# A change to a kernel

A Trainium2 kernel in raw Bass. Each change is traced through the code before it is run; then its result is given, and at the end why.

## The inputs

From the reference program:

~~~python
kernel_name = 'mk_adaln_d1_jaxref_r4_b8a0bd'
~~~

The reference program's inputs, by name, type and shape:

~~~text
L0_attn_hidden_states: float32 [32, 512, 256]
L0_attn_Wq: float32 [256, 256]
L0_attn_bq: float32 [256]
L0_attn_Wk: float32 [256, 256]
L0_attn_bk: float32 [256]
L0_attn_Wv: float32 [256, 256]
L0_attn_bv: float32 [256]
L0_attn_Wo: float32 [256, 256]
L0_attn_bo: float32 [256]
L0_attn_rel_bias: float32 [32, 16]
L0_ffn_w_gate: float32 [704, 256]
L0_ffn_w_up: float32 [704, 256]
L0_ffn_w_down: float32 [256, 704]
L0_c: float32 [32, 256]
L0_wmod: float32 [256, 1536]
~~~

## The kernel

This version passes the check below. Parts that the changes do not touch are left out, as marked.

~~~python
from contextlib import ExitStack
from functools import lru_cache
import numpy as np
import concourse.bass as bass
from concourse import mybir
F32 = mybir.dt.float32
F32R = mybir.dt.float32r
BF16 = mybir.dt.bfloat16
F16 = mybir.dt.float16
I32 = mybir.dt.int32
ALU = mybir.AluOpType
ACT = mybir.ActivationFunctionType
AX = mybir.AxisListType
P = 128
B, S, D = 32, 512, 256
H, HD = 16, 16
FF = 704
NT = S // P
DT = D // P
FT = -(-FF // P)
FR = FF - (FT - 1) * P
BLK = 16
BUCKETS, MAX_DIST = 32, 64
HALF = 64
# ... lines 25 to 36 left out
RING_S, RING_M = 2, 3
G4 = 4
C_ID, C_JLO, C_JHI, C_J2, C_IND, C_E, C_S0, C_S31, C_M = 0, 128, 256, 384, 512, 1024, 1536, 1664, 1792
C_W = C_M + 2 * NU + 4
def bucket_of(d):
    rp = max(d, 0)
# ... lines 43 to 52 left out
        for part in range(2):
# ... lines 54 to 57 left out
    for part in range(3):
# ... lines 59 to 72 left out
class Steps:
    def __init__(self, sem, names):
        self.sem, self.names = sem, names.split()
    def value(self, unit, name):
        return unit * len(self.names) + (self.names.index(name) + 1)
# ... lines 78 to 81 left out
def wait(eng, sem, value):
    if not (isinstance(value, int) and value <= 0):
        eng.wait_ge(sem, value)
def after(eng, steps, unit, name):
    wait(eng, steps.sem, steps.value(unit, name))
# ... lines 87 to 93 left out
JOBS = job_table()
# ... lines 95 to 118 left out
class Iteration:
# ... lines 120 to 129 left out
    def has_tile(self, s, lag):
        return self.steady or 0 <= NT * (self.n - 1) + s // 4 - 1 - lag < B * NT
    def tile(self, s, lag):
        return self.n * NT + (s // 4 - 1 - lag - NT)
    def half(self, shift):
# ... lines 135 to 137 left out
    def job(self, s, kind):
        at = [(t, k) for t, _, k in JOBS].index((s, kind))
# ... lines 140 to 144 left out
    def two_before(self, s, kind):
        at = [(t, k) for t, _, k in JOBS].index((s, kind))
# ... lines 147 to 149 left out
        past = [(m, t, k) for m in range(self.n - 2, self.n + 1) for i, (t, _, k) in enumerate(JOBS)
                if (m < self.n or i < at) and m >= FIRST and has_job(k, m, t)]
# ... lines 152 to 160 left out
def build(nc, x, wq, wk, wv, wo, bq, bk, bv, bo, rel, wg, wu, wd, c_t, wmod, cst, rows_dram, band_dram, parts_dram, out):
    with ExitStack() as ctx:
        def sb(name, shape, dt=F32):
            return ctx.enter_context(nc.sbuf_tensor(name, shape, dt))
        def sem(name):
# ... lines 166 to 172 stand in the diff
        values = sb("values", [P, 2, NT, H * VW + 32 - VW])
# ... lines 174 to 180 stand in the diff
        mod_col = sb("mod_col", [P, 4])
        band_t = sb("band_t", [P, H, P], F16)
        band_m = sb("band_m", [P, H, 3 * HALF], F16)
# ... lines 184 to 190 stand in the diff
        v_bias = sb("v_bias", [P, D])
        neg_half, eps = sb("neg_half", [P, NT]), sb("eps", [P, NT])
        wait_pad = sb("wait_pad", [P, 1])
# ... lines 194 to 203 stand in the diff
        xq_h, xq_l = sb("xq_h", [P, DT, P], F32R), sb("xq_l", [P, DT, P], F32R)
        tanh = sb("tanh", [P, 2, CHUNK])
# ... lines 206 to 212 stand in the diff
        ps_o = ctx.enter_context(nc.psum_tensor("ps_o", [P, S], F32))
        ps_x = ctx.enter_context(nc.psum_tensor("ps_x", [P, 2, S], F32))
        loaded, loaded2 = sem("weights_loaded"), sem("rows_loaded")
        setup_stored = sem("setup_stored")
        su_pe, su_act, su_dve, su_pool = sem("setup_pe"), sem("setup_act"), sem("setup_dve"), sem("setup_pool")
        x_loaded = sem("x_loaded")
        xres_loaded = [sem(f"xres_loaded_{t}") for t in range(NT)]
# ... lines 220 to 222 left out
        max_placed = [sem("max_placed_0"), sem("max_placed_1")]
        stored = [sem(f"stored_{t}") for t in range(NT)]
        scores_ready, exp_done, pv_done = sem("scores_ready"), sem("exp_done"), sem("pv_done")
# ... lines 226 to 228 left out
        a_dve = Steps(sem("a_dve"), "st0 st1 st2 st3 ag0 ag1 ag2 ag3 xh0 xh1 xh2 xh3")
        a_pool = Steps(sem("a_pool"), "eps rstd col")
        a_act = Steps(sem("a_act"), "h0a h0b h1a h1b p0 hi0 p1 hi1 p2 hi2 p3 hi3")
        mid_act = Steps(sem("mid_act"), "mid")
        rest_pool, low_pool = Steps(sem("rest_pool"), "rest"), Steps(sem("low_pool"), "low")
        v_dve = Steps(sem("v_dve"), "v0 v1")
        m_act = Steps(sem("m_act"), "rows")
        o_dve = Steps(sem("o_dve"), "recip ctx")
        f1_act = Steps(sem("f1_act"), "ctxT")
        f1_dve = Steps(sem("f1_dve"), "ctxl ga res st ag xh amax scale inv exp magic add sub")
        f1_pool = Steps(sem("f1_pool"), "xplus eps rstd mul add xn q")
# ... lines 240 to 246 stand in the diff
            if kind in TILEWISE:
# ... lines 248 to 254 stand in the diff
            if kind[0] == "x":
                return a_act, b, ("h0b", "h1b")[int(kind[2])]
            if kind[0] == "p":
# ... lines 258 to 260 left out
            if kind[0] == "m":
                return m_act, 2 * b + int(kind[1]), "rows"
            return o_dve, 4 * b + (s // 4 + 3) % 4, "ctx"
        raw = k_rows[0][:].rearrange("p h s -> p (h s)").bitcast(F32)
# ... lines 265 to 271 stand in the diff
        rel_sb = csb[0:BUCKETS, 2304:2304 + H]
        bo_sb = csb[0:B, 2560:2560 + D]
        mod = proj[:].rearrange("p a s -> p (a s)")[0:B, :]
        mod2 = x_in[:].rearrange("p t d -> p (t d)")[0:B, :]
        mrow = context[:].rearrange("p a t d -> p (a t d)")[0:B, 0:5 * D].rearrange("p (a d) -> p a d", a=5)
        mtmp = context[:].rearrange("p a t d -> p (a t d)")[0:B, 5 * D:8 * D].rearrange("p (a d) -> p a d", a=3)
# ... lines 278 to 284 stand in the diff
            "p (h u) -> p h u", h=H) for i in range(5)]
# ... lines 286 to 291 stand in the diff
            width = FF - n0
            return w[:, kt, 2 * n0 + op * width:2 * n0 + (op + 1) * width].rearrange("p (c n) -> p c n", c=1)
        def from_bank(job, w):
            return setup_a[:, job % 3, 0:w].rearrange("p (c n) -> p c n", c=2 if w > CHUNK else 1)
        x_v = x.rearrange("b (t p) d -> p b t d", p=P)
# ... lines 297 to 300 left out
        def _(sp):
            def load(dst, src):
                sp.dma_start(dst, src).then_inc(loaded, 16)
# ... lines 304 to 313 left out
            sp.wait_ge(su_pool, 1)
            for i, w in enumerate((wg, wu)):
                at = i * FT * D
# ... lines 317 to 320 left out
            sp.wait_ge(su_dve, SD["mrow"])
            sp.dma_start(rows_dram, mrow).then_inc(setup_stored, 16)
            sp.wait_ge(su_act, SA["band"])
            sp.dma_start(band_dram, band_sb).then_inc(setup_stored, 16)
            sp.wait_ge(setup_stored, 32)
            sp.wait_ge(su_pe, SP_["wT"])
            vec = band_dram
            for half in range(2):
                sp.dma_start(hank1[HALF * half:HALF * (half + 1)],
                             bass.AP(vec.tensor, vec.offset, [[1, HALF], [S, H], [1, P]])).then_inc(loaded2, 16)
            sp.dma_start(hank2, bass.AP(vec.tensor, vec.offset + 3 * HALF,
                                        [[1, P], [S, H], [1, 3 * HALF]])).then_inc(loaded2, 16)
            sp.wait_ge(su_dve, SD["end"])
            sp.wait_ge(su_act, SA["end"])
            def load_x(b):
                after(sp, a_act, b - 1, "h1b")
                sp.dma_start(x_in[:], x_v[:, bass.ds(b, 1), :, :].rearrange("p b t d -> p (b t) d")).then_inc(x_loaded, 16)
# ... lines 338 to 342 left out
            def replicate(it, half):
                wait(sp, scores_ready, 64 * it.n + 32 * (half + 1))
                for op, dst in ((0, q_rows[it.par]), (1, k_rows[it.par])):
                    wait(sp, parts_stored[2 * half + op], 16 * (it.n + 3))
                    src = parts_dram[it.par, half, op].rearrange("(h d) c n -> c d h n", d=HD)
                    for term, part in enumerate((TERMS_Q, TERMS_K)[op]):
                        sp.dma_start(dst[16 * term:16 * term + 16, 8 * half:8 * half + 8, :],
                                     src[part]).then_inc(replicated[half], 16)
            def emit(whole):
                it = whole
                n, par = it.n, it.par
                for s in range(16):
                    it = whole.fresh(sp, s)
                    n = it.n
                    if s in (10, 14) and it.has(2):
                        for p in ((0, 1) if s == 10 else (2, 3)):
                            after(sp, low_pool, 4 * (n + 2) + p, "low")
                            wait(sp, replicated[p // 2], 16 * N_REP * (n + 1))
                            sp.dma_start(parts_dram[par, p // 2, p % 2], parts[:, p % 2]).then_inc(parts_stored[p], 16)
                    if s == 11 and it.has(2):
                        replicate(it, 0)
                    if s == 0 and it.has(2):
                        load_x(n + 2)
                    if s == 12 and it.has(0):
# ... lines 367 to 374 stand in the diff
                        shift = 1 - half
                        if it.has(shift):
# ... lines 377 to 383 stand in the diff
                        sp.dma_start(out_v[:, bass.ds(it.tile(s, 2), 1), :].rearrange("p b d -> p (b d)"),
                                     x_mid[:, tt, :]).then_inc(stored[tt], 16)
                if it.has(2):
                    replicate(it, 1)
            iterations(sp, emit)
            for done in stored:
                sp.wait_ge(done, 16 * B)
        @block.tensor
        def _(pe):
            mm, tr = nc.tensor.matmul, nc.tensor.transpose
            pe.wait_ge(loaded, N_LOAD)
            pe.wait_ge(su_dve, SD["silu"])
            for n in range(3):
                for t in range(DT):
# ... lines 398 to 402 left out
            mm(setup_b[:, 1, H:2 * H], csb[0:BUCKETS, C_S31:C_S31 + P], rel_sb, start=True, stop=True).then_inc(su_pe, 1)
            pe.wait_ge(su_act, SA["ident"])
            pe.wait_ge(su_dve, SD["mrow"])
# ... lines 406 to 410 left out
            job = 0
            for op in range(2):
                for kt in range(DT):
                    for nts in (range(4), range(4, FT)):
                        if job >= 3:
                            pe.wait_ge(su_act, SA["w"] + job - 2)
                            pe.wait_ge(su_dve, SD["lo"] + job - 2)
                        for k, nt in enumerate(nts):
                            at = (op * FT + nt) * D + kt * P
                            m = tr(setup_a[:, job % 3, k * P:(k + 1) * P], raw[:, at:at + P], ident[:])
                        m.then_inc(su_pe, 1)
                        job += 1
# ... lines 423 to 429 stand in the diff
                m.then_inc(su_pe, 1)
                job += 1
            pe.wait_ge(su_dve, SD["end"])
            pe.wait_ge(su_act, SA["end"])
            pe.wait_ge(su_pool, SO["end"])
            def scores(it, s, j):
                h, kb = G4 * (s // 4) + j, s % 4
                at = 4 * s + j
                bank = at % RING_S
                if s % 8 == 0 and j == 0:
                    wait(pe, max_placed[s // 8], 16 * (it.n + 1))
                wait(pe, exp_done, it.n * 64 + ring_freed(at, RING_S))
                qr, kr = q_rows[it.par], k_rows[it.par]
                k0 = kb * P
# ... lines 444 to 448 left out
            def maxima(it, s, j):
# ... lines 450 to 454 left out
                if h % 8 == 0 and j == 0:
                    wait(pe, replicated[h // 8], 16 * N_REP * (b + 1))
                wait(pe, max_done, b * 64 + ring_freed(4 * h + j, RING_M))
                mm(ps_m[:, bank, :], q_rows[par][0:ROW_MAX, h, j * P:(j + 1) * P], k_rows[par][0:ROW_MAX, h, :],
                   start=True, stop=False)
                k0, c0 = (0, HALF) if j == 0 else (j * P - HALF, 0)
                mm(ps_m[:, bank, k0:j * P + P], rev[:, 2, :], band_m[:, h, c0:], start=False,
                   stop=True).then_inc(mscores_ready, 1)
            def weigh(it, s):
# ... lines 464 to 468 left out
                g, kb = u // 4, u % 4
                wait(pe, exp_done, prev * 64 + 4 * (u + 1))
                if u == 0:
                    after(pe, v_dve, prev, "v1")
                if kb == 0:
                    wait(pe, sum_copied, prev * 4 + g)
# ... lines 475 to 486 stand in the diff
                    return
                number, bank = it.job(s, kind)
                before = it.two_before(s, kind)
# ... lines 490 to 493 left out
                tile = it.tile(s, {"ctxT": 0, "wo": 0, "hT0": 2, "hT1": 2, "down": 2}.get(kind, 1))
                t = (s // 4 + 7 - {"ctxT": 0, "wo": 0, "hT0": 2, "hT1": 2, "down": 2}.get(kind, 1)) % NT
                if kind in ("xT0", "xT1"):
                    half = int(kind[2])
                    after(pe, a_dve, n + 2, f"xh{2 * half + 1}")
                    for k in range(2):
                        for dt in range(DT):
                            m = tr(ps[:, (k * DT + dt) * P:(k * DT + dt + 1) * P],
                                   x_in[:, 2 * half + k, dt * P:(dt + 1) * P], ident[:])
                elif kind[0] == "p":
                    p = int(kind[1])
                    w, half = (w_q, w_k)[p % 2], p // 2
# ... lines 506 to 516 left out
                elif kind in ("m0", "m1"):
                    half = int(kind[1])
                    shift = 1 - half
                    wait(pe, max_done, (n + shift) * 64 + 32 * (half + 1))
                    m = tr(ps[0:32, 0:P], neg_max[:, (par + shift) % 2, 32 * half:32 * half + 32], ident[:])
                elif kind == "oT":
                    g = (s // 4 + 3) % 4
                    wait(pe, sum_copied, (n if s >= 4 else n - 1) * 4 + g + 1)
                    for k in range(NT):
                        m = tr(ps[:, k * P:(k + 1) * P], o_t[:, k * P:(k + 1) * P], ident[:])
                elif kind == "ctxT":
# ... lines 528 to 530 left out
                    for dt in range(DT):
                        m = tr(ps[:, dt * P:(dt + 1) * P], context[:, bpar, t, dt * P:(dt + 1) * P], ident[:])
                elif kind == "wo":
                    after(pe, f1_dve, tile, "ctxl")
                    m = product(ps[:, 0:D], (ctx_h, ctx_l), (w_o_h, w_o_l))
                elif kind == "xqT":
                    after(pe, f1_pool, tile, "q")
                    for dt in range(DT):
                        m = tr(ps[:, dt * P:(dt + 1) * P], ffn_in[:, dt * P:(dt + 1) * P], ident[:])
# ... lines 540 to 546 stand in the diff
                        m = tr(ps[:, k * P:(k + 1) * P], hidden[:, t % 2, k * P:(k + 1) * P], ident[:])
                elif kind == "hT1":
                    after(pe, f3_pool, tile, "q")
# ... lines 550 to 559 stand in the diff
                for s in range(16):
                    it = whole.fresh(pe, s)
                    n = it.n
                    for j in range(4):
# ... lines 564 to 568 left out
                        for slot, pos, kind in JOBS:
                            if (slot, pos) == (s, j):
                                job(it, s, kind)
            iterations(pe, emit)
        @block.scalar
        def _(act):
            A = nc.scalar.activation
            act.wait_ge(loaded, N_LOAD)
            A(c_th, c_sb, ACT.Tanh, scale=0.5).then_inc(su_act, 1)
            A(ident[:], csb[:, C_ID:C_ID + P], ACT.Copy).then_inc(su_act, 1)
            act.wait_ge(su_pe, SP_["mod"])
            A(mod[:, 0:2 * S], setup_a[0:B, 0:2, :].rearrange("p a s -> p (a s)"), ACT.Copy).then_inc(su_act, 1)
            A(mod2[:, 0:S], setup_a[0:B, 2, :], ACT.Copy).then_inc(su_act, 1)
            act.wait_ge(su_pe, SP_["rel"])
            A(band_sb, setup_b[0:H, 0, :], ACT.Copy).then_inc(su_act, 1)
            A(c031, setup_b[:, 1, 0:2 * H], ACT.Copy).then_inc(su_act, 1)
            act.wait_ge(su_pe, SP_["modT"])
            A(mod_cols[:].rearrange("p b c -> p c b"), ps_x[:, 0, 0:4 * B].rearrange("p (c b) -> p c b", c=4),
              ACT.Copy).then_inc(su_act, 1)
            job = 0
            for op in range(2):
                for kt in range(DT):
                    for n0, w in ((0, 4 * P), (4 * P, FF - 4 * P)):
                        act.wait_ge(su_pe, SP_["modT"] + job + 1)
                        A(gate_up(w_gu_h, kt, op, n0), from_bank(job, w), ACT.Copy).then_inc(su_act, 1)
                        job += 1
# ... lines 595 to 601 stand in the diff
            def read_job(it, s, kind):
                number, bank = it.job(s, kind)
                act.wait_ge(job_ready, number + 1)
                return ps_x[:, bank, :]
            def emit(whole):
                it = whole
                n, par = it.n, it.par
                for s in range(16):
# ... lines 610 to 612 left out
                    for j in range(4):
                        if it.has(0):
                            e = n * 64 + (4 * s + j)
# ... lines 616 to 622 stand in the diff
                            if it.steady or 0 <= ob < B:
                                wait(act, pv_done, ob * 16 + 4 * (og + 1))
                                after(act, o_dve, ob * 4 + og - 1, "ctx")
                                A(o_t[:], ps_o[:], ACT.Copy).then_inc(sum_copied, 1)
                        if (s, j) in MID_AT and it.has(2):
                            p = MID_AT.index((s, j))
                            after(act, rest_pool, 4 * (n + 2) + p, "rest")
                            A(parts[:, p % 2, 1, :], proj[:, p % 2, :], ACT.Copy).then_inc(mid_act.sem, 1)
                        for slot, pos, kind in JOBS:
                            if (slot, pos) != (s, j) or not it.has_job(s, kind):
                                continue
                            if kind in ("xT0", "xT1"):
                                half = int(kind[2])
                                ps = read_job(it, s, kind)
# ... lines 637 to 639 left out
                                src = ps.rearrange("p (k t q) -> p k t q", k=2, t=DT)
                                for dt in range(DT):
                                    i = A(h_t[:, dt, 2 * half * P:(2 * half + 2) * P].rearrange("p (k q) -> p k q", k=2),
                                          src[:, :, dt, :], ACT.Identity, scale=mod_col[:, dt:dt + 1],
                                          bias=mod_col[:, 2 + dt:3 + dt]).then_inc(a_act.sem, 1)
                            elif kind[0] == "p":
                                p = int(kind[1])
                                ps = read_job(it, s, kind)
                                after(act, low_pool, 4 * (n + 2) + p - 2, "low")
                                wait(act, parts_stored[(p + 2) % 4], 16 * (n + 2 + p // 2))
                                for o in (proj[:, p % 2, :], parts[:, p % 2, 0, :]):
                                    A(o, ps, ACT.Identity, scale=1.0 if p % 2 else 0.25,
                                      bias=(b_q, b_k)[p % 2][:, p // 2:p // 2 + 1]).then_inc(a_act.sem, 1)
                            elif kind in ("m0", "m1"):
# ... lines 654 to 661 stand in the diff
                                i = A(ctx_h[:].rearrange("p a q -> p (a q)"), ps[:, 0:D], ACT.Copy).then_inc(f1_act.sem, 1)
                            elif kind == "xqT":
                                ps = read_job(it, s, kind)
                                after(act, f2_dve, it.tile(s, 2), "h2")
                                i = A(xq_h[:].rearrange("p a q -> p (a q)"), ps[:, 0:D], ACT.Copy).then_inc(f2_act.sem, 1)
                            elif kind[0] == "g":
                                c = int(kind[1])
                                ps = read_job(it, s, kind)
                                if c == 0:
                                    after(act, f2_dve, it.tile(s, 2), "h2")
                                if c == 2:
                                    after(act, f2_dve, it.tile(s, 1), "h0")
                                w = CHUNKS[c][1]
                                A(tanh[:, c % 2, 0:w], ps[:, 0:w], ACT.Tanh, scale=0.5).then_inc(f2_act.sem, 1)
# ... lines 676 to 686 stand in the diff
            v = nc.vector
            done = [0]
            def step(instr):
                done[0] += 1
                instr.then_inc(su_dve, 1)
                dve.wait_ge(su_dve, done[0])
            def mark(name):
                assert SD[name] == done[0], (name, done[0])
            dve.wait_ge(loaded, N_LOAD)
            dve.wait_ge(su_act, 1)
            step(v.scalar_tensor_tensor(c_th, c_th, 1.0, c_sb, ALU.add, ALU.mult))
            step(v.tensor_scalar(c_th, c_th, 0.5, None, ALU.mult))
            mark("silu")
            step(v.tensor_scalar(b_q[:], b_q[:], 0.25, None, ALU.mult))
            dve.wait_ge(su_act, SA["mod"])
# ... lines 702 to 732 left out
            dve.wait_ge(su_act, SA["rel"])
# ... lines 734 to 745 left out
            step(v.tensor_scalar(kc[3][CR], kcb[CR, 0], sel[0], sel[3], ALU.mult, ALU.add))
            step(v.scalar_tensor_tensor(kc[3][CR], kcb[CR, 1], sel[1], kc[3][CR], ALU.mult, ALU.add))
            step(v.scalar_tensor_tensor(kc[3][CR], kc[2][CR], sel[2], kc[3][CR], ALU.mult, ALU.add))
            ind = csb[CR, C_IND:C_IND + S]
            step(v.tensor_copy(x_in[CR].rearrange("p t d -> p (t d)")[:, 0:S], ind))
            ind = x_in[CR].rearrange("p t d -> p (t d)")[:, 0:S]
            step(v.tensor_copy(w_o_h[:], w_o_raw))
            step(v.tensor_tensor(w_o_l[:], w_o_raw, w_o_h[:].bitcast(F32), ALU.subtract))
            mark("lo")
            job = 0
            for op in range(2):
                for kt in range(DT):
                    for n0, w in ((0, 4 * P), (4 * P, FF - 4 * P)):
                        dve.wait_ge(su_act, SA["w"] + job + 1)
# ... lines 760 to 765 stand in the diff
            step(v.tensor_tensor(band_t[HALF:P], hank1[HALF:P], band_t[HALF:P], ALU.subtract))
            step(v.tensor_copy(band_m[:], hank2))
            step(v.memset(band_m[HALF:P, :, 2 * HALF:3 * HALF], 0.0))
            step(v.memset(band_m[0:HALF, :, 0:HALF], 0.0))
            for i in range(2):
                step(v.tensor_copy(k_rows[i][CR].rearrange("p h (u k) -> p h u k", k=HALF),
                                   kc[3][CR].unsqueeze(3).broadcast_to([P - ROWS_QK, H, NU, HALF])))
                step(v.tensor_copy(q_rows[i][CR], ind.unsqueeze(1).broadcast_to([P - ROWS_QK, H, S])))
            mark("end")
            dve.wait_ge(su_act, SA["end"])
            dve.wait_ge(su_pool, SO["end"])
            def read_job(it, s, kind):
                number, bank = it.job(s, kind)
                dve.wait_ge(job_ready, number + 1)
                return ps_x[:, bank, :]
            def blocks(ap):
                return ap.rearrange("p (a b) -> p a b", b=BLK)
            def reduce_max(it, s, j):
# ... lines 784 to 787 left out
                wait(dve, mscores_ready, b * 64 + (4 * h + j + 1))
# ... lines 789 to 792 left out
            def layer_norm_1(it, s, j):
                unit = it.n + 2
                if (s, j) in LN1_STATS:
                    t = LN1_STATS.index((s, j))
                    if t == 0:
                        wait(dve, x_loaded, 16 * (unit + 1))
# ... lines 799 to 806 left out
                if s == 4 and j in (2, 3):
                    for t in (2 * j - 4, 2 * j - 3):
                        v.tensor_scalar(x_in[:, t, :], x_in[:, t, :], mean_var[:, t, 0:1], rstd[:, t:t + 1],
                                        ALU.subtract, ALU.mult).then_inc(a_dve.sem, 1)
# ... lines 811 to 817 left out
            def normalize_context(it, s):
                og = (s // 4 + 3) % 4
                ob, opar = (it.n, it.par) if s >= 4 else (it.n - 1, 1 - it.par)
                unit = ob * 4 + og
# ... lines 822 to 832 left out
            def magic(steps, u, power, value):
                v.tensor_scalar(power.bitcast(I32), value.bitcast(I32), EXPONENT, None,
                                ALU.bitwise_and).then_inc(steps.sem, 1)
                after(dve, steps, u, "exp")
                v.tensor_scalar(power, power, 1.0, MAGIC, ALU.max, ALU.mult).then_inc(steps.sem, 1)
            def block_scales(steps, u, scale, inv, value):
                v.tensor_reduce(scale, blocks(value), AX.X, ALU.max, apply_absolute_value=True).then_inc(steps.sem, 1)
                after(dve, steps, u, "amax")
                v.tensor_scalar(scale, scale, 1.0 / 6.0, 1e-12, ALU.mult, ALU.max).then_inc(steps.sem, 1)
                after(dve, steps, u, "scale")
                v.reciprocal(inv, scale).then_inc(steps.sem, 1)
            def low_of(it, s, kind, by_act, by_dve, u, high, low):
                ps = read_job(it, s, kind)
# ... lines 846 to 851 stand in the diff
                t = (s // 4 + 7) % NT
# ... lines 853 to 863 stand in the diff
                if at == (1, 1):
                    after(dve, f1_dve, u, "res")
                    v.bn_stats(stats2[:], x_mid[:, t, :]).then_inc(f1_dve.sem, 1)
                    after(dve, f1_dve, u, "st")
                    v.memset(wait_pad[:], 0.0)
                    v.bn_aggr(mean_var2[:], stats2[:]).then_inc(f1_dve.sem, 1)
                if at == (1, 2):
                    after(dve, f1_pool, u, "rstd")
                    if it.has_job(s - 1, "xqT"):
                        wait(dve, job_ready, it.job(s - 1, "xqT")[0] + 1)
                    v.tensor_scalar(ffn_in[:], x_mid[:, t, :], mean_var2[:, 0:1], rstd2[:],
                                    ALU.subtract, ALU.mult).then_inc(f1_dve.sem, 1)
                if at == (2, 1):
                    after(dve, f1_pool, u, "add")
                    block_scales(f1_dve, u, scale2[:], inv2[:], ffn_in[:])
                if at == (2, 2):
# ... lines 880 to 882 left out
                    v.tensor_tensor(ffn_in[:], ffn_in[:], exp2[:], ALU.add).then_inc(f1_dve.sem, 1)
                if at == (2, 3):
                    after(dve, f1_dve, u, "add")
                    v.tensor_tensor(ffn_in[:], ffn_in[:], exp2[:], ALU.subtract).then_inc(f1_dve.sem, 1)
            def silu_times_up(it, job_slot, c):
# ... lines 888 to 892 left out
                v.scalar_tensor_tensor(tanh[:, c % 2, 0:w], tanh[:, c % 2, 0:w], 1.0, ps[:, 0:w], ALU.add,
                                       ALU.mult).then_inc(f2_dve.sem, 1)
# ... lines 895 to 897 left out
                v.scalar_tensor_tensor(hid[:, c0:c0 + w], tanh[:, c % 2, 0:w], 0.5, ps[:, w:2 * w],
                                       ALU.mult, ALU.mult).then_inc(f2_dve.sem, 1)
            def add_ffn(it, s):
                u = it.tile(s, 2)
                t = (s // 4 + 5) % NT
                rp = it.par if s < 12 else 1 - it.par
                ps = read_job(it, s, "down")
                v.tensor_tensor(exp2[:], ps[:, 0:D], mod_rows[:, rp, 4, :], ALU.mult).then_inc(f3_dve.sem, 1)
                after(dve, f3_dve, u, "gb")
                v.tensor_tensor(x_mid[:, t, :], exp2[:], x_mid[:, t, :], ALU.add).then_inc(f3_dve.sem, 1)
            def emit(whole):
                for s in range(16):
# ... lines 910 to 912 left out
                    for j in range(4):
                        at = (r, j)
                        if at == (0, 1) and it.has_tile(s, 0):
                            low_of(it, s, "ctxT", f1_act, f1_dve, it.tile(s, 0), ctx_h, ctx_l)
                        if at == (0, 3) and it.has_tile(s, 1):
                            low_of(it, s, "xqT", f2_act, f2_dve, it.tile(s, 1), xq_h, xq_l)
# ... lines 919 to 922 left out
                        if at == (1, 0) and it.has_tile(s, 0):
                            add_attention(it, s)
                        if at == (1, 2) and it.has_job(s, "oT"):
                            normalize_context(it, s)
# ... lines 927 to 932 stand in the diff
                        if it.has(2):
                            layer_norm_1(it, s, j)
                        if it.has_tile(s, 0):
                            ln2_and_fp4(it, s, at)
                        if it.has_tile(s, 1):
                            u = it.tile(s, 1)
                            hid = hidden[:, g % 2, :]
                            if at == (3, 0):
                                after(dve, f2_dve, u, "h2")
                                after(dve, f3_pool, u - 1, "q")
                                block_scales(f2_dve, u, scale3[:], inv3[:], hid)
                        if at == (3, 3) and it.has_tile(s, 1):
# ... lines 945 to 950 left out
        def _(pool):
            q = nc.gpsimd
            q.memset(raw[:, (FT - 1) * D:FT * D], 0.0)
            q.memset(raw[:, (2 * FT - 1) * D:2 * FT * D], 0.0).then_inc(su_pool, 1)
# ... lines 955 to 958 left out
            for k, (w, n) in enumerate(((raw[:, 0:NG], NG), (ex[:, 2560:2560 + 2 * FF], 2 * FF))):
# ... lines 960 to 964 left out
                pool.wait_ge(su_dve, SD[f"inv{k}"])
                q.tensor_tensor(xb, wb, b16(inv_w), ALU.mult).then_inc(su_pool, 1)
                pool.wait_ge(su_dve, SD[f"round{k}"])
                q.tensor_tensor(wb, xb, b16(amax_w), ALU.mult).then_inc(su_pool, 1)
            pool.wait_ge(su_dve, SD["end"])
            pool.wait_ge(su_act, SA["end"])
# ... lines 971 to 974 left out
            def rest(it, s):
                if s in REST_AT and it.has(2):
# ... lines 977 to 979 left out
                    q.tensor_tensor(pr, pr, parts[:, p % 2, 0, :], ALU.subtract).then_inc(rest_pool.sem, 1)
            def low(it, s):
                for p in range(4):
                    if s == LOW_AT[p] and it.has(2):
                        after(pool, mid_act, 4 * (it.n + 2) + p, "mid")
                        q.tensor_tensor(parts[:, p % 2, 2, :], proj[:, p % 2, :], parts[:, p % 2, 1, :],
                                        ALU.subtract).then_inc(low_pool.sem, 1)
            def emit(whole):
                for s in range(16):
# ... lines 989 to 991 left out
                    u, t = it.tile(s, 0), (g + 7) % NT
                    rp = 1 - par if s >= 4 else par
                    if s == 4 and it.has(2):
                        after(pool, a_dve, n + 2, "ag3")
                        q.tensor_tensor(mean_var[:, :, 1], mean_var[:, :, 1], eps[:], ALU.add).then_inc(a_pool.sem, 1)
# ... lines 997 to 999 left out
                        q.tensor_copy(mod_col[:], mod_cols[:, bass.ds(n + 2, 1), :].rearrange("p b c -> p (b c)")
                                      ).then_inc(a_pool.sem, 1)
                    rest(it, s)
                    if r == 0:
# ... lines 1004 to 1011 stand in the diff
                            after(pool, f3_dve, old, "magic")
                            q.tensor_tensor(hid, hid, exp3[:], ALU.add).then_inc(f3_pool.sem, 1)
                            after(pool, f3_pool, old, "add")
                            q.tensor_tensor(hid, hid, exp3[:], ALU.subtract).then_inc(f3_pool.sem, 1)
                            after(pool, f3_pool, old, "sub")
                            q.tensor_tensor(blocks(hid), blocks(hid), spread(scale3[:], FF // BLK),
                                            ALU.mult).then_inc(f3_pool.sem, 1)
                    if r == 1:
                        if it.has_tile(s, 0):
                            after(pool, f1_dve, u, "ag")
                            q.tensor_tensor(mean_var2[:, 1:2], mean_var2[:, 1:2], eps[:, 0:1],
                                            ALU.add).then_inc(f1_pool.sem, 1)
                            after(pool, f1_pool, u, "eps")
                            q.tensor_tensor(rstd2[:], mean_var2[:, 1:2], neg_half[:, 0:1], ALU.pow).then_inc(f1_pool.sem, 1)
                            after(pool, f1_dve, u, "xh")
                            q.tensor_tensor(ffn_in[:], ffn_in[:], mod_rows[:, rp, 2, :], ALU.mult).then_inc(f1_pool.sem, 1)
                            after(pool, f1_pool, u, "mul")
                            q.tensor_tensor(ffn_in[:], ffn_in[:], mod_rows[:, rp, 3, :], ALU.add).then_inc(f1_pool.sem, 1)
                        low(it, s)
                    if r == 2:
                        if it.has_tile(s, 0):
                            after(pool, f1_dve, u, "inv")
                            q.tensor_tensor(blocks(ffn_in[:]), blocks(ffn_in[:]), spread(inv2[:], D // BLK),
                                            ALU.mult).then_inc(f1_pool.sem, 1)
                            after(pool, f1_dve, u, "sub")
                            q.tensor_tensor(blocks(ffn_in[:]), blocks(ffn_in[:]), spread(scale2[:], D // BLK),
                                            ALU.mult).then_inc(f1_pool.sem, 1)
                    if r == 3 and it.has_tile(s, 1):
                        hid = hidden[:, g % 2, :]
                        after(pool, f2_dve, it.tile(s, 1), "inv")
                        q.tensor_tensor(blocks(hid), blocks(hid), spread(inv3[:], FF // BLK),
                                        ALU.mult).then_inc(f2_pool.sem, 1)
            iterations(pool, emit)
# ... lines 1045 to 1051 stand in the diff
    import concourse.bacc as bacc
    from concourse.bass_utils import run_bass_kernel_spmd
    def get(name):
        return np.ascontiguousarray(inputs["L0_" + name])
    arrays = {
        "x": get("attn_hidden_states"), "wq": get("attn_Wq"), "wk": get("attn_Wk"), "wv": get("attn_Wv"),
        "wo": get("attn_Wo"), "bq": np.ascontiguousarray(get("attn_bq").reshape(DT, P).T),
        "bk": np.ascontiguousarray(get("attn_bk").reshape(DT, P).T), "bv": get("attn_bv"), "bo": get("attn_bo"),
# ... lines 1060 to 1064 left out
    rows = nc.dram_tensor("mod_rows_dram", (B, 5, D), F32, kind="Internal").ap()
# ... lines 1066 to 1071 left out
~~~

## The check

Each version is built for the chip and then run in the instruction-level simulator with its race detector on. The run must end, and the outputs must be finite and agree with the reference within bounds. A version can fail by a data race, a semaphore race, a deadlock, NaN or inf, wrong values, a read of memory that it has not written, or a refusal by the build. The simulator fills memory that was never written with NaN and refuses most reads of bytes that still belong to an earlier tile. The race detector takes semaphore waits and drains, with what follows from them, as order. Queue order serves between TensorE's matmuls and transposes, except in the row-tile case below; on another engine it does not order a compute instruction's write after an earlier compute instruction's read, whatever the distance. It also counts as data races, when nothing orders them, two engines on one PSUM bank and 32-partition quadrant, reads included; two matmuls from different row tiles of one tiling mode into one bank and quadrant; and two Pool instructions in which different Q7 cores both read or both write the same 16 partitions, the cores being counted from each operand's start partition. A wait on an engine's compute instruction covers its earlier compute instructions. Most reads of SBUF or PSUM bytes last written under another tensor's name are refused, padding included.

## Change 1, to the kernel above

~~~diff
--- before.py
+++ after.py
@@ -166,7 +166,7 @@
             return ctx.enter_context(nc.semaphore(name))
         q_rows = [sb(f"q_rows{i}", [P, H, S], BF16) for i in range(2)]
         k_rows = [sb(f"k_rows{i}", [P, H, S], BF16) for i in range(2)]
-        probs = sb("probs", [P, 2, G4, S])
+        probs = sb("probs", [P, 6, S])
         parts = sb("parts", [P, 2, 3, S], BF16)
         proj = sb("proj", [P, 2, S])
         h_t = sb("h_t", [P, DT, S])
@@ -174,7 +174,6 @@
         x_in = sb("x_in", [P, NT, D])
         o_t = sb("o_t", [P, S])
         context = sb("context", [P, 2, NT, D])
-        x_res = sb("x_res", [P, 2, D])
         x_mid = sb("x_mid", [P, NT, D])
         mod_rows = sb("mod_rows", [P, 2, 5, D])
         mod_cols = sb("mod_cols", [P, B, 4])
@@ -184,7 +183,7 @@
         w_q, w_k, w_v = (sb(n, [P, DT, D]) for n in ("w_q", "w_k", "w_v"))
         w_o_h, w_o_l = sb("w_o_h", [P, DT, D], F32R), sb("w_o_l", [P, DT, D], F32R)
         w_gu_h, w_gu_l = sb("w_gu_h", [P, DT, 2 * FF], F32R), sb("w_gu_l", [P, DT, 2 * FF], F32R)
-        w_dn = sb("w_dn", [P, FT, D])
+        w_dn_h, w_dn_l = sb("w_dn_h", [P, FT, D], F32R), sb("w_dn_l", [P, FT, D], F32R)
         ident = sb("ident", [P, P])
         rev = sb("rev", [P, 3, P], F16)
         b_q, b_k = sb("b_q", [P, DT]), sb("b_k", [P, DT])
@@ -194,10 +193,9 @@
         stats, mean_var, rstd = sb("stats", [P, NT, 6]), sb("mean_var", [P, NT, 2]), sb("rstd", [P, NT])
         stats2, mean_var2, rstd2 = sb("stats2", [P, 6]), sb("mean_var2", [P, 2]), sb("rstd2", [P, 1])
         neg_max = sb("neg_max", [P, 2, H * NT])
-        max_rows = sb("max_rows", [32, 2, P], BF16)
+        max_rows = sb("max_rows", [32, P], BF16)
         denom = sb("denom", [P, NT, G4])
         ctx_h, ctx_l = sb("ctx_h", [P, DT, P], F32R), sb("ctx_l", [P, DT, P], F32R)
-        x_plus = sb("x_plus", [P, D])
         ffn_in = sb("ffn_in", [P, D])
         exp2 = sb("exp2", [P, D])
         scale2, inv2 = sb("scale2", [P, D // BLK]), sb("inv2", [P, D // BLK])
@@ -206,7 +204,7 @@
         hidden = sb("hidden", [P, 2, FF])
         exp3 = sb("exp3", [P, FF])
         scale3, inv3 = sb("scale3", [P, FF // BLK]), sb("inv3", [P, FF // BLK])
-        hq_t = sb("hq_t", [P, FT, P])
+        hq_h, hq_l = sb("hq_h", [P, FT, P], F32R), sb("hq_l", [P, FT, P], F32R)
         rings = ctx.enter_context(nc.psum_tensor("rings", [P, RING_S + RING_M, S], F32))
         ps_s, ps_m = rings[:, 0:RING_S, :], rings[:, RING_S:, :]
         setup_a, setup_b = rings[:, 0:3, :], rings[:, 3:5, :]
@@ -240,7 +238,7 @@
         f2_act = Steps(sem("f2_act"), "xqT tanh0 tanh1 tanh2")
         f2_dve = Steps(sem("f2_dve"), "xql u0 h0 u1 h1 u2 h2 amax scale inv")
         f2_pool = Steps(sem("f2_pool"), "xn")
-        f3_dve = Steps(sem("f3_dve"), "exp magic gb out")
+        f3_dve = Steps(sem("f3_dve"), "exp magic hql0 hql1 hql2 gb out")
         f3_pool = Steps(sem("f3_pool"), "add sub q")
         f3_act = Steps(sem("f3_act"), "hT0 hT1 hT1r")
         def reader(n, s, kind):
@@ -248,7 +246,7 @@
                 tile = tile_of(kind, n, s)
                 steps, name = {
                     "ctxT": (f1_dve, "ctxl"), "wo": (f1_dve, "ga"), "xqT": (f2_dve, "xql"), "g0": (f2_dve, "h0"),
-                    "g1": (f2_dve, "h1"), "g2": (f2_dve, "h2"), "hT0": (f3_act, "hT0"), "hT1": (f3_act, "hT1r"),
+                    "g1": (f2_dve, "h1"), "g2": (f2_dve, "h2"), "hT0": (f3_dve, "hql0"), "hT1": (f3_dve, "hql2"),
                     "down": (f3_dve, "gb")}[kind]
                 return steps, tile, name
             b = batch_of(kind, n, s)
@@ -265,7 +263,7 @@
         nrm = k_rows[1][:].rearrange("p h s -> p (h s)").bitcast(F32)
         ex = q_rows[0][:].rearrange("p h s -> p (h s)").bitcast(F32)
         csb = q_rows[1][:].rearrange("p h s -> p (h s)").bitcast(F32)
-        wm = probs[:].rearrange("p a j s -> p (a j s)")
+        wm = probs[:].rearrange("p a s -> p (a s)")
         wmod_sb = wm[:, 0:DT * 6 * D].rearrange("p (t n) -> p t n", t=DT)
         c_sb = csb[:, 2048:2048 + DT * B].rearrange("p (t b) -> p t b", t=DT)
         c_th = csb[:, 2176:2176 + DT * B].rearrange("p (t b) -> p t b", t=DT)
@@ -278,7 +276,7 @@
         band_sb = h_t[:].rearrange("p a s -> p (a s)")[0:H, 0:S]
         hank1 = wm[:, 0:H * P].rearrange("p (h n) -> p h n", h=H)
         hank2 = nrm[:, 0:H * 3 * HALF].rearrange("p (h n) -> p h n", h=H)
-        amax_w, inv_w = x_res[:, 0, :], x_res[:, 1, :]
+        amax_w, inv_w = (hidden[:].rearrange("p a n -> p (a n)")[:, i:i + 256] for i in (512, 768))
         w_o_raw = hidden[:].rearrange("p a n -> p (a n)")[:, 0:DT * D].rearrange("p (t n) -> p t n", t=DT)
         c031 = x_mid[:].rearrange("p t d -> p (t d)")[:, 0:2 * H]
         kc = [x_mid[:].rearrange("p t d -> p (t d)")[:, 64 + P * i:64 + P * (i + 1)].rearrange(
@@ -286,6 +284,8 @@
         kcb = parts[:].rearrange("p a c s -> p (a c s)")[:, 0:2 * P].rearrange("p (a h u) -> p a h u", a=2, h=H)
         CR = slice(ROWS_QK, P)
         NG = 2 * FT * D
+        def prob(unit, j):
+            return probs[:, 2 * (unit % 2) + j if j < 2 else 2 + j, :]
         def gate_up(w, kt, op, n0):
             if n0 == 0:
                 return w[:, kt, 0:4 * CHUNK].rearrange("p (c o n) -> p c o n", c=2, o=2)[:, :, op, :]
@@ -367,8 +367,8 @@
                         load_rows(n, par)
                     if s % 4 == 0 and it.has_tile(s, -1):
                         t = s // 4
-                        after(sp, f1_pool, it.tile(s, -1) - 2, "xplus")
-                        sp.dma_start(x_res[:, t % 2, :], x_v[:, bass.ds(n - 1, 1), t, :].rearrange("p b d -> p (b d)")
+                        wait(sp, stored[t], 16 * (n - 1))
+                        sp.dma_start(x_mid[:, t, :], x_v[:, bass.ds(n - 1, 1), t, :].rearrange("p b d -> p (b d)")
                                      ).then_inc(xres_loaded[t], 16)
                     if s in (3, 12):
                         half = 0 if s == 12 else 1
@@ -377,7 +377,7 @@
                             qr = q_rows[(par + shift) % 2]
                             after(sp, m_act, 2 * (n + shift) + half, "rows")
                             sp.dma_start(qr[ROW_MAX:ROW_MAX + 1, 8 * half:8 * half + 8, :].rearrange(
-                                "p h (b q) -> p (h b) q", q=P), max_rows[:, half, :]).then_inc(max_placed[half], 16)
+                                "p h (b q) -> p (h b) q", q=P), max_rows[:]).then_inc(max_placed[half], 16)
                     if s % 4 == 3 and it.has_tile(s, 2):
                         after(sp, f3_dve, it.tile(s, 2), "out")
                         tt = (s // 4 + NT - 3) % NT
@@ -423,7 +423,7 @@
             for kt in range(FT):
                 kn = P if kt < FT - 1 else FR
                 pe.wait_ge(su_act, SA["w"] + job - 2)
-                pe.wait_ge(su_dve, SD["lo"] + min(job - 2, 4 * DT))
+                pe.wait_ge(su_dve, SD["lo"] + job - 2)
                 for nt in range(DT):
                     m = tr(setup_a[0:kn, job % 3, nt * P:(nt + 1) * P],
                            ex[:, 2560 + nt * FF + kt * P:2560 + nt * FF + kt * P + kn], ident[:])
@@ -475,12 +475,13 @@
                 for j in range(G4):
                     h = G4 * g + j
                     m = mm(ps_o[32 * j:32 * j + 32, :], values[:, par, kb, h * VW:h * VW + 32],
-                           probs[:, u % 2, j, :], start=kb == 0, stop=kb == NT - 1)
+                           prob(u, j), start=kb == 0, stop=kb == NT - 1)
                 m.then_inc(pv_done, 1)
-            def product(out, left, right, columns=slice(None)):
-                terms = [(a, b, dt) for dt in range(DT) for a, b in ((0, 0), (0, 1), (1, 0))]
+            def product(out, left, right, tiles=DT, columns=slice(None)):
+                terms = [(a, b, dt) for dt in range(tiles) for a, b in ((0, 0), (0, 1), (1, 0))]
                 for i, (a, b, dt) in enumerate(terms):
-                    m = mm(out, left[a][:, dt, :], right[b][:, dt, columns], start=i == 0, stop=i == len(terms) - 1)
+                    kn = P if dt < FT - 1 else FR
+                    m = mm(out, left[a][0:kn, dt, :], right[b][0:kn, dt, columns], start=i == 0, stop=i == len(terms) - 1)
                 return m
             def job(it, s, kind):
                 if not it.has_job(s, kind):
@@ -540,7 +541,7 @@
                 elif kind[0] == "g":
                     c, w = CHUNKS[int(kind[1])]
                     after(pe, f2_dve, tile, "xql")
-                    m = product(ps[:, 0:2 * w], (xq_h, xq_l), (w_gu_h, w_gu_l), slice(2 * c, 2 * c + 2 * w))
+                    m = product(ps[:, 0:2 * w], (xq_h, xq_l), (w_gu_h, w_gu_l), DT, slice(2 * c, 2 * c + 2 * w))
                 elif kind == "hT0":
                     after(pe, f3_pool, tile, "q")
                     for k in range(4):
@@ -550,10 +551,8 @@
                     tr(ps[:, 0:P], hidden[:, t % 2, 4 * P:5 * P], ident[:])
                     m = tr(ps[0:FR, P:2 * P], hidden[:, t % 2, 5 * P:FF], ident[:])
                 elif kind == "down":
-                    after(pe, f3_act, tile, "hT1r")
-                    for k in range(FT):
-                        kn = P if k < FT - 1 else FR
-                        m = mm(ps[:, 0:D], hq_t[0:kn, k, :], w_dn[0:kn, k, :], start=k == 0, stop=k == FT - 1)
+                    after(pe, f3_dve, tile, "hql2")
+                    m = product(ps[:, 0:D], (hq_h, hq_l), (w_dn_h, w_dn_l), FT)
                 m.then_inc(job_ready, 1)
             def emit(whole):
                 it = whole
@@ -595,7 +594,7 @@
             for kt in range(FT):
                 kn = P if kt < FT - 1 else FR
                 act.wait_ge(su_pe, SP_["modT"] + job + 1)
-                A(w_dn[0:kn, kt, :], setup_a[0:kn, job % 3, 0:D], ACT.Copy).then_inc(su_act, 1)
+                A(w_dn_h[0:kn, kt, :], setup_a[0:kn, job % 3, 0:D], ACT.Copy).then_inc(su_act, 1)
                 job += 1
             act.wait_ge(su_dve, SD["end"])
             act.wait_ge(su_pool, SO["end"])
@@ -616,7 +615,9 @@
                             wait(act, scores_ready, e + 1)
                             if j == 0:
                                 wait(act, pv_done, n * 16 + (s - 1))
-                            A(probs[:, s % 2, j, :], ps_s[:, (4 * s + j) % RING_S, :], ACT.Exp).then_inc(exp_done, 1)
+                            if j == 2:
+                                wait(act, pv_done, n * 16 + s)
+                            A(prob(s, j), ps_s[:, (4 * s + j) % RING_S, :], ACT.Exp).then_inc(exp_done, 1)
                         if (r, j) == (0, 1):
                             ob = n if s >= 4 else n - 1
                             og = (g + 3) % 4
@@ -654,8 +655,8 @@
                                 half = int(kind[1])
                                 b = n + 1 - half
                                 ps = read_job(it, s, kind)
-                                wait(act, max_placed[half], 16 * b)
-                                i = A(max_rows[:, half, :], ps[0:32, 0:P], ACT.Copy).then_inc(m_act.sem, 1)
+                                wait(act, max_placed[1 - half], 16 * (b + half))
+                                i = A(max_rows[:], ps[0:32, 0:P], ACT.Copy).then_inc(m_act.sem, 1)
                             elif kind == "ctxT":
                                 ps = read_job(it, s, kind)
                                 after(act, f1_dve, it.tile(s, 1), "ga")
@@ -676,11 +677,11 @@
                             elif kind == "hT0":
                                 ps = read_job(it, s, kind)
                                 after(act, f3_dve, it.tile(s, 3), "gb")
-                                i = A(hq_t[:, 0:4, :].rearrange("p a q -> p (a q)"), ps, ACT.Copy).then_inc(f3_act.sem, 1)
+                                i = A(hq_h[:, 0:4, :].rearrange("p a q -> p (a q)"), ps, ACT.Copy).then_inc(f3_act.sem, 1)
                             elif kind == "hT1":
                                 ps = read_job(it, s, kind)
-                                A(hq_t[:, 4, :], ps[:, 0:P], ACT.Copy).then_inc(f3_act.sem, 1)
-                                i = A(hq_t[0:FR, 5, :], ps[0:FR, P:2 * P], ACT.Copy).then_inc(f3_act.sem, 1)
+                                A(hq_h[:, 4, :], ps[:, 0:P], ACT.Copy).then_inc(f3_act.sem, 1)
+                                i = A(hq_h[0:FR, 5, :], ps[0:FR, P:2 * P], ACT.Copy).then_inc(f3_act.sem, 1)
             iterations(act, emit)
         @block.vector
         def _(dve):
@@ -760,6 +761,12 @@
                         step(v.tensor_tensor(gate_up(w_gu_l, kt, op, n0), from_bank(job, w),
                                              gate_up(w_gu_h, kt, op, n0).bitcast(F32), ALU.subtract))
                         job += 1
+            for kt in range(FT):
+                kn = P if kt < FT - 1 else FR
+                dve.wait_ge(su_act, SA["w"] + job + 1)
+                step(v.tensor_tensor(w_dn_l[0:kn, kt, :], setup_a[0:kn, job % 3, 0:D], w_dn_h[0:kn, kt, :].bitcast(F32),
+                                     ALU.subtract))
+                job += 1
             dve.wait_ge(su_pe, SP_["wT"])
             dve.wait_ge(loaded2, 48)
             step(v.tensor_copy(band_t[:], hank1))
@@ -846,6 +853,14 @@
                 after(dve, by_act, u, kind)
                 v.tensor_tensor(low[:].rearrange("p a q -> p (a q)"), ps[:, 0:D],
                                 high[:].rearrange("p a q -> p (a q)").bitcast(F32), ALU.subtract).then_inc(by_dve.sem, 1)
+            def low_of_hidden(it, s, part):
+                ps = read_job(it, s, f"hT{part}")
+                for i, (k0, k1, kn) in enumerate(((0, 4, P),) if part == 0 else ((4, 5, P), (5, 6, FR))):
+                    after(dve, f3_act, it.tile(s, 2), ("hT0", "hT1", "hT1r")[part + i])
+                    cols = (k0 - 4 * part) * P
+                    v.tensor_tensor(hq_l[0:kn, k0:k1, :].rearrange("p a q -> p (a q)"), ps[0:kn, cols:cols + (k1 - k0) * P],
+                                    hq_h[0:kn, k0:k1, :].rearrange("p a q -> p (a q)").bitcast(F32),
+                                    ALU.subtract).then_inc(f3_dve.sem, 1)
             def add_attention(it, s):
                 par, n = it.par, it.n
                 u = it.tile(s, 0)
@@ -853,11 +868,10 @@
                 rp = 1 - par if s >= 4 else par
                 ps = read_job(it, s - 1, "wo")
                 wait(dve, rows_loaded[rp], 16 * (it.half(-1 if s >= 4 else -2) + 1))
-                wait(dve, stored[t], 16 * (n - 1 if s >= 4 else n - 2))
-                v.tensor_tensor(x_mid[:, t, :], ps[:, 0:D], mod_rows[:, rp, 0, :], ALU.mult).then_inc(f1_dve.sem, 1)
+                v.tensor_tensor(exp2[:], ps[:, 0:D], mod_rows[:, rp, 0, :], ALU.mult).then_inc(f1_dve.sem, 1)
                 after(dve, f1_pool, u, "xplus")
                 after(dve, f1_dve, u, "ga")
-                v.tensor_tensor(x_mid[:, t, :], x_mid[:, t, :], x_plus[:], ALU.add).then_inc(f1_dve.sem, 1)
+                v.tensor_tensor(x_mid[:, t, :], exp2[:], x_mid[:, t, :], ALU.add).then_inc(f1_dve.sem, 1)
             def ln2_and_fp4(it, s, at):
                 u = it.tile(s, 0)
                 t = (s // 4 + 7) % NT
@@ -927,6 +941,8 @@
                         if at in CHUNK_AT and it.has_tile(s, 1):
                             c = CHUNK_AT[at]
                             silu_times_up(it, s - 1 if c == 1 else s, c)
+                        if at in ((2, 1), (2, 2)) and it.has_tile(s, 2):
+                            low_of_hidden(it, s, j - 1)
                         if at == (3, 1) and it.has_tile(s, 2):
                             add_ffn(it, s)
                         reduce_max(it, s, j)
@@ -1004,8 +1020,7 @@
                         if it.has_tile(s, 0):
                             wait(pool, xres_loaded[t], 16 * ((n if s >= 4 else n - 1)))
                             wait(pool, rows_loaded[rp], 16 * (it.half(-1 if s >= 4 else -2) + 1))
-                            after(pool, f1_dve, u - 1, "res")
-                            q.tensor_tensor(x_plus[:], x_res[:, t % 2, :], mod_rows[:, rp, 1, :],
+                            q.tensor_tensor(x_mid[:, t, :], x_mid[:, t, :], mod_rows[:, rp, 1, :],
                                             ALU.add).then_inc(f1_pool.sem, 1)
                         if it.has_tile(s, 2):
                             old, hid = it.tile(s, 2), hidden[:, (g + 1) % 2, :]
@@ -1045,7 +1060,7 @@
 SP_ = {"mod": 1, "rel": 2, "modT": 3, "wT": 3 + 4 * DT + FT}
 SA = {"ident": 2, "mod": 4, "band": 5, "rel": 6, "w": 7, "end": 7 + 4 * DT + FT}
 SD = {"silu": 2, "mrow": 19, "inv0": 22, "round0": 26, "inv1": 29, "round1": 33, "lo": 49,
-      "end": 49 + 4 * DT + 5 + 4}
+      "end": 49 + 4 * DT + FT + 5 + 4}
 SO = {"wq": 7, "end": 7}
 _INS = ["x", "wq", "wk", "wv", "wo", "bq", "bk", "bv", "bo", "rel", "wg", "wu", "wd", "c_t", "wmod", "cst"]
 def kernel(**inputs):
~~~

### Trace

1. The hunks, in the diff's order:
   - `probs` goes from 8 to 6 slots of S; `x_res` and `x_plus` go.
   - `w_dn` and `hq_t` become F32R pairs, high and low; `max_rows` loses its half index.
   - `f3_dve` gains hql0, hql1, hql2; the readers of hT0 and hT1 become hql0 and hql2.
   - Setup: `wm` is reshaped and `amax_w`, `inv_w` move into `hidden`; `prob()` is added.
   - SP loads the residual into `x_mid[:, t]` behind `stored[t]`; the `max_rows` DMA uses one buffer.
   - PE: setup wait, `prob(u, j)`, `product` with a tile count, `down` as a product.
   - ACT: w_dn_h copies, a pv wait at j == 2, `max_rows` guard, hq_h copies.
   - DVE: six w_dn_l steps, `low_of_hidden`, `add_attention` through `exp2`.
   - Pool adds in place in `x_mid`; SD["end"] grows by FT.

2. Space. Removed per partition: probs 4096, x_res 2048, x_plus 1024, max_rows 256, together 7424 bytes. Added: w_dn_l 6144 and hq_l 3072, together 9216. Growth is 1792 bytes, and the total cannot be formed from the printed lines.

3. Setup aliases. `wm` needs DT*6*D = 3072 columns and probs has 6*512 = 3072. hank1 takes 2048. `amax_w` is columns 512 to 767 of hidden and `inv_w` 768 to 1023, below 1408 and clear of `w_o_raw` at 0 to 511. The widths used are 3072/16 = 192 and 1408/16 = 88. These fit.

4. Setup counts. After "lo": 8 gate_up steps, 6 new steps, 5 for band_t and band_m, 4 for rows, which is 49+8+6+5+4. New DVE step for job 8 waits SA["w"]+9, the count at which ACT has done that copy. PE job 11 reuses bank 2 and waits SD["lo"]+9, so the job 8 low part is finished. Count and order agree.

5. Probability slots. prob(s,0) and prob(s,1) alternate over 0..3; j = 2, 3 always use 4 and 5. At s = 0, n = 1 ACT waits pv_done 16, all of batch 0; at s = 5, n*16+5, so units 0..4 are read; at s = 15, n*16+15. Can ACT stall PE for ever? Already at s = 4, j = 1 ACT waits pv_done n*16+4 for the o_t copy, before exp (4,2), so unit 3's weighing cannot depend on exp (4,2). The placement of weigh in other steps is left out, but the same lag there gives no cycle.

6. `max_rows`. m1 of batch n waits max_placed[0] >= 16(n+1), the half 0 placement of batch n issued at s = 12 of n-1. m0 of batch n+1 waits max_placed[1] >= 16(n+1), issued at s = 3 of n. Each waits for the immediately preceding reader of the shared buffer, with no circle.

7. Residual in `x_mid`. At s = 0, n = 2, the load is t = 0 of batch 1 and waits stored[0] >= 16, batch 0's store, issued at s = 15 of n = 1. At s = 4 the load of t = 1 waits for the store issued at s = 3. That store follows "out", which covers DVE's earlier uses. Pool reads t = 0 at s = 4 after xres_loaded[0] >= 16n. DVE adds after "xplus". First load, n = 1: the wait is 0, and SP has passed the setup "end" waits over the `kc` aliases.

8. `exp2` as scratch at (1,0). Does anything order this write after the "out" read of exp2 at (3,1) of the previous group? DVE waits on the wo job, whose matmul waited on "ctxl", a DVE instruction issued at (0,1), later than "out". A wait on it covers "out". The later magic at (2,2) comes after the wait on "res" at (1,1). Ordered in both directions.

9. Low part of the hidden transpose, buffers. hq_h is rewritten after "gb" of the previous tile, which followed `down`; hq_l is rewritten by DVE, which itself waited for that job in `add_ffn`. `down` waits "hql2", which follows all three high copies. The 64-row tail uses kn = FR on every operand. Step names are issued as exp, magic, hql0, hql1, hql2, gb, out.

10. The same, as to PSUM. hT0 is one ACT read and one DVE read with `after(dve, f3_act, ..., "hT0")` between. hT1 has two ACT reads of one bank: `A(hq_h[:, 4, :], ps[:, 0:P])`, then `A(hq_h[0:FR, 5, :], ps[0:FR, P:2 * P])`, FR = 64. In `low_of_hidden` with part = 1, i = 0 the wait is on name index 1, "hT1", the first of them only. DVE then reads `ps[0:128, 0:P]`. ACT's second read, "hT1r", covers partitions 0..63 of the same bank, quadrants 0 and 1. Disjoint columns do not help: the Trainium skill's PSUM page says two engines on one bank and quadrant collide even when both read.

11. Does another wait order "hql1" against "hT1r"? ACT's hT1r waits on nothing of DVE after hT1. On DVE, `read_job` waits only for PE's transposes, and the "hT1r" wait comes with i = 1, after hql1 is issued. A chunk at (2,2) whose tanh ACT runs after hT1r would cover it; CHUNK_AT and JOBS are left out. DVE's `h2` is first needed at (3,0), so nothing printed puts such a wait before hql1. In the before version ACT alone read this job's result, so the missing wait had no effect.

12. The bank's next writer waits "hql2", so PE is ordered. The job slots of hT0 and hT1 are unseen, and no deadlock follows from printed lines.

13. The moved residual, the shared exp2, the probability slots and `max_rows` are all ordered. The unclosed pair is DVE's hql1 read beside ACT's hT1r read in one PSUM bank, for every tile. The forecast is a reported PSUM bank conflict, subject only to a hidden wait in the left-out schedule.

Verdict before the run: it fails with a data race (chance of passing: 14 in 100).

### Result

The version failed with a data race.

~~~text
PsumBankConflict: PSUM bank conflict (core 0): DVE READ(ps_x) and the earlier Activation READ(ps_x) both use PSUM bank 6, partitions 0-31, and nothing orders them: the earlier instruction is Activation instruction #232 and engine DVE is only synchronized with Activation instructions through #231.
Prior Instruction I-10568 : ACT Activation out=[dt.float32r@hq_h_set+640:[[768, 64], [1, 128]]] in=[dt.float32@ps_x_set+128:[[1024, 64], [1, 128]], 0, 1, 0] func=ActivationFunctionType.Copy  update:S[f3_act]++1
Current Instruction I-14602 : DVE TensorTensor wait:S[f3_act]>=2 out=[dt.float32r@hq_l_set+512:[[768, 128], [1, 128]]] in=[dt.float32@ps_x_set:[[1024, 128], [1, 128]], dt.float32@hq_h_set+512:[[768, 128], [1, 128]]] op=AluOpType.subtract  update:S[f3_dve]++1
~~~

## Trying a fix

Steps 10 and 11 found this fault: Activation #232 is hT1r, reading columns 128-255 of bank 6, while DVE's hql1 waits only `S[f3_act]>=2`, which is hT1, #231. The repair tried holds both DVE reads until hT1r, count 3 for that tile.

~~~diff
--- before.py
+++ after.py
@@ -857,5 +857,5 @@
                 ps = read_job(it, s, f"hT{part}")
                 for i, (k0, k1, kn) in enumerate(((0, 4, P),) if part == 0 else ((4, 5, P), (5, 6, FR))):
-                    after(dve, f3_act, it.tile(s, 2), ("hT0", "hT1", "hT1r")[part + i])
+                    after(dve, f3_act, it.tile(s, 2), ("hT0", "hT1r")[part])
                     cols = (k0 - 4 * part) * P
                     v.tensor_tensor(hq_l[0:kn, k0:k1, :].rearrange("p a q -> p (a q)"), ps[0:kn, cols:cols + (k1 - k0) * P],
~~~

For part 1 both subtractions now follow both ACT reads of the bank; part 0 still waits for its only ACT read. ACT issues hT1r directly after hT1 with no wait on DVE between, and DVE already waited for hT1r before hql2, so no circle appears. No count and no space changes. The remaining risk is a later fault in the moved residual, the shared buffers or the left-out schedule, which the early stop may have hidden. Chance of passing: 80 in 100.

The patched version passed the check.

The pass confirms that hql1 and hql2 now come after both ACT reads of the bank; the patched version was not run on a chip. It cures the fault: the bank itself needs the order, though the first subtraction takes no data from hT1r. It gives up only the overlap of hql1 with ACT's second copy, and all of the change stays. The pass does not prove the other hunks one by one.

## Why change 1 failed

A PSUM bank is guarded by bank and quadrant, not by column, and reads by two engines count. The check's text states this, and so does the Trainium skill's PSUM page. Before the change ACT alone read this job's result, and the reader entry `(f3_act, "hT1r")` held back the next PE writer. On a chip an overlap in time would raise `PSUM_COLLISION` and mostly return wrong data to the readers.

The trace in hindsight. The forecast before the run was right, and step 10 decided it. Step 11 looked for a covering wait and rested partly on the left-out `CHUNK_AT` and `JOBS`; the message settles that doubt, since it shows no wait of DVE that reached the second read. The pass of the patched version agrees with steps 3 to 9 on the aliases, counts, probability slots, `max_rows`, residual loads, `exp2` and hidden buffers, and with step 12 in that no deadlock showed, as far as the simulator shows.

To carry over. When a second engine starts to access a PSUM bank that another engine accesses in several instructions, check that every two accesses of the two engines that share a quadrant are ordered, one way or the other, even where both are reads and the columns are disjoint. A wait matched to each slice's data need not keep the engines off one bank and quadrant.
